# A change to a kernel

A Trainium2 kernel in raw Bass. Each change is traced through the code before it is run; then its result is given, and at the end why.

## The inputs

From the reference program:

~~~python
kernel_name = 'mk_flamingo_gated_d2_seqx_r4_7be636'
~~~

The reference program's inputs, by name, type and shape:

~~~text
x: float32 [16, 112, 256]
ctx_1024: float32 [16, 375, 256]
mask_BxS2_ik0: int32 [16, 375]
g_xattn: float32 [2]
g_ffn: float32 [2]
L0_xattn_ln_t_g: float32 [256]
L0_xattn_ln_t_b: float32 [256]
L0_xattn_ln_a_g: float32 [256]
L0_xattn_ln_a_b: float32 [256]
L0_xattn_Wq: float32 [256, 256]
L0_xattn_bq: float32 [256]
L0_xattn_Wk: float32 [256, 256]
L0_xattn_bk: float32 [256]
L0_xattn_Wv: float32 [256, 256]
L0_xattn_bv: float32 [256]
L0_xattn_ln_p_g: float32 [256]
L0_xattn_ln_p_b: float32 [256]
L0_ffn_router_DE: float32 [256, 8]
L0_ffn_w1_eDF: float32 [8, 256, 704]
L0_ffn_w3_eDF: float32 [8, 256, 704]
L0_ffn_w2_eFD: float32 [8, 704, 256]
L0_ffn_ws1_DF: float32 [256, 704]
L0_ffn_ws3_DF: float32 [256, 704]
L0_ffn_ws2_FD: float32 [704, 256]
L1_xattn_w1_w: float32 [256, 256]
L1_xattn_w1_b: float32 [256]
L1_xattn_w2_w: float32 [256, 512]
L1_xattn_w2_b: float32 [256]
L1_ffn_Wr: float32 [256, 8]
L1_ffn_rb: float32 [8]
L1_ffn_W1: float32 [8, 256, 512]
L1_ffn_W2: float32 [8, 512, 256]
L1_ffn_W3: float32 [8, 256, 512]
L1_ffn_Ws1: float32 [256, 512]
L1_ffn_Ws2: float32 [512, 256]
L1_ffn_Ws3: float32 [256, 512]
~~~

## The kernel

This version passes the check below. Parts that the changes do not touch are left out, as marked.

~~~python
from contextlib import ExitStack
import concourse.bass as bass
from concourse import mybir
F32 = mybir.dt.float32
I32 = mybir.dt.int32
ACT = mybir.ActivationFunctionType
ALU = mybir.AluOpType
AX_X = mybir.AxisListType.X
P = 128
NB, T, S, D = 16, 112, 375, 256
KD = D // P
SJ = 3
SR = S // SJ
SPLIT = 112
KV1 = 8
YR = 4
# ... lines 17 to 20 left out
E = 8
# ... lines 22 to 24 left out
GT = 4
GN = GT * T
FIRST, LAST = -4, NB + 5
VECTORS, SMALL = 6, 11
class Layer:
    def __init__(self, n, F, K):
        self.n, self.F, self.K = n, F, K
        self.FC = -(-F // P)
# ... lines 33 to 39 stand in the diff
    def rows(self, c):
        return min(P, self.F - c * P)
LAYERS = (Layer(0, 704, 1), Layer(1, 512, 2))
class Arena:
    def __init__(self, *parts):
        self.parts = [[t, a, b] for t, a, b in parts]
    def take(self, *shape):
        n = 1
        for s in shape:
            n *= s
        for part in self.parts:
            t, a, b = part
            if a + n <= b:
                part[1] = a + n
                v = t[:, a:a + n]
                if len(shape) == 2:
                    v = v.rearrange("p (a b) -> p a b", a=shape[0])
                if len(shape) == 3:
                    v = v.rearrange("p (a b c) -> p a b c", a=shape[0], b=shape[1])
                if len(shape) == 4:
                    v = v.rearrange("p (a b c d) -> p a b c d", a=shape[0], b=shape[1], c=shape[2])
                return v
        raise ValueError("arena is full")
class Count:
    def __init__(self, sem, start=0):
        self.sem, self.start = sem, start
    def at(self, value):
        return value + self.start if self.start else value
class Steps:
    def __init__(self, count):
        self.sem, self.n, self.base = count.sem if count else None, 0, 0
    def one(self):
        self.n += 1
        return 1
# ... lines 74 to 80 stand in the diff
    c = (part + 1) // 2
    return (c + 1) % 2 + (0 if part % 2 else 2)
def ups(l, g, c):
    return g * (l.FC - l.half(l.FC - 1)) + c + 1
# ... lines 85 to 92 left out
def flamingo(nc, x, ctx, mask, g_xattn, g_ffn, ln_t_g, ln_t_b, ln_a_g, ln_a_b, Wq, bq, Wk, bk, Wv, bv, ln_p_g,
# ... lines 94 to 99 left out
    with stack:
# ... lines 101 to 104 left out
        yg = [nc.dram_tensor(f"returned{l.n}", [NB * T * l.K + l.tiles * P, D], F32, kind="Internal").ap()
              for l in LAYERS]
        mask_rows = nc.dram_tensor("mask_rows", [NB, S], F32, kind="Internal").ap()
        xn_rows = [nc.dram_tensor(f"xn_rows{l.n}", [NB, T, D], F32, kind="Internal").ap() for l in LAYERS]
        WCOLS = LAYERS[0].F * 4 * E + LAYERS[0].FC * D * E
        W = sb("expert_weights", WCOLS)
        xs_t = sb("x_stream", NB * D)
        xnT_t = sb("xn_turned", KD * NB * T)
        R = sb("work", 7936)
        KT = sb("layer_constants", 1792)
# ... lines 115 to 118 left out
        xnT = xnT_t[:, :].rearrange("p (k n) -> p k n", k=KD)
        def expert_views(l):
            n13 = E * 4 * l.F
            gu = W[:, 0:n13].rearrange("p (e m k f) -> p e m k f", e=E, m=2, k=KD)
            back = W[:, n13:n13 + E * l.FC * D].rearrange("p (e c d) -> p e c d", e=E, c=l.FC)
            return gu, back
        wgu, wback = zip(*[expert_views(l) for l in LAYERS])
        l0, l1 = LAYERS
        used1 = E * 4 * l1.F + E * l1.FC * D
        spare = (((W, (E - 1) * 4 * l0.F, E * 4 * l0.F), (W, WCOLS - l0.FC * D, WCOLS)), ((W, used1, WCOLS),))
        f = Arena((fixed, 0, 800))
        ident = f.take(P)
        ones = f.take(P)
        before = f.take(T)
# ... lines 133 to 150 left out
        def both_layers(name, l, total):
            if name not in kept:
                kept[name] = sem(name)
            return Count(kept[name], total * l.n)
        def one_layer(kind, name, l):
            return Count(sem(f"{kind}{l.n}_{name}"))
# ... lines 157 to 160 left out
        A, B = [], []
        for l in LAYERS:
            a = Attn()
            ar = Arena((R, 0, 7936), *spare[l.n])
            a.kv_ring = 4 if l.n == 0 else KV1
            if l.n == 0:
# ... lines 167 to 173 stand in the diff
            if l.n == 0:
                ar = Arena(*spare[0])
                a.mask_add = ar.take(2, S)
            a.probs = ar.take(S)
            a.pT = ar.take(SJ, T)
            a.crossT = ar.take(KD, T)
            a.tT = ar.take(KD, T)
            a.qT = ar.take(2, KD, T)
            a.xt = ar.take(2, D)
            if l.n == 0:
                a.cross = ar.take(2, D)
            a.xn = ar.take(2, D)
            k = Arena((KT, 0, 1792))
            if l.n == 0:
                a.Aqk, a.Wv, a.gp, a.bp, a.vbias = k.take(KD, D), k.take(KD, D), k.take(D), k.take(D), k.take(D)
                tmp = Arena((xnT_t, 0, KD * NB * T))
                a.Wq_r, a.Wk_r, a.WqT, a.WkT = (tmp.take(KD, D) for _ in range(4))
                a.bvec = tmp.take(KD, P)
                a.vrow = tmp.take(D)
                a.mask_i = tmp.take(S).bitcast(I32)
# ... lines 194 to 200 stand in the diff
            a.setup_act = one_layer("a", "setup_act", l)
            a.setup_dve = one_layer("a", "setup_dve", l)
            a.dve_own = one_layer("a", "dve_own", l)
            a.dve_chain = one_layer("a", "dve_chain", l)
            if l.n == 0:
                a.x_done = one_layer("a", "x_done", l)
                a.mask_all = one_layer("a", "mask_all", l)
                a.mask_sum = one_layer("a", "mask_sum", l)
                a.mask_stored = one_layer("a", "mask_stored", l)
            else:
                a.y_in = [one_layer("a", f"y_in{u}", l) for u in range(YR)]
                a.xpart_done = one_layer("a", "xpart_done", l)
                a.xpart_read = one_layer("a", "xpart_read", l)
                a.x2_done = one_layer("a", "x2_done", l)
                a.b2_in = one_layer("a", "b2_in", l)
# ... lines 216 to 240 left out
            a.raw_in = [one_layer("a", f"raw_in{u}", l) for u in range(4 if l.n == 0 else KV1)]
# ... lines 242 to 245 left out
            if l.n == 0:
                m.midT_s = Arena((R, 0, 2688)).take(l.FC, GN)
                sar = Arena((R, 3072, 5888))
                m.ws_gu = sar.take(2, KD, 5 * P)
                m.ws_mix = sar.take(KD, P)
                m.ws_back = Arena((R, 6400, 7936)).take(l.FC, D)
                m.silu_s = [KT[:, 0:GN], R[:, 5888:5888 + GN]]
            else:
                far = Arena((W, used1 + 4096, WCOLS))
                m.ws_gu = far.take(2, KD, l.F)
                m.ws_back = far.take(l.FC, D)
                m.midT_s = far.take(l.FC, GN)
                silu2 = far.take(2, GN)
                m.silu_s = [silu2[:, 0], silu2[:, 1]]
                m.fin = Arena((R, 3840, 7936)).take(FR, 2, D)
            sar = Arena(*spare[0]) if l.n == 0 else Arena((R, 0, 7936), (W, used1, used1 + 4096))
# ... lines 262 to 264 left out
            early = m.ohc.rearrange("p n c -> p (n c)")
            (m.sel, m.eq, m.oh0, m.oh1, m.both, m.acc, m.acc2, m.tot, m.rank) = (
                early[:, j * NB * E:(j + 1) * NB * E].rearrange("p (b e) -> p b e", e=E) for j in range(9))
# ... lines 268 to 279 left out
            m.pad_i = sar.take(l.tiles).bitcast(I32)
            m.colf = sar.take(P)
            m.tcmp = sar.take(l.tiles, E)
            m.dest = sar.take(NB * l.K)
# ... lines 284 to 301 stand in the diff
            m.iota_done = one_layer("f", "iota_done", l)
            m.up_copied = one_layer("f", "up_copied", l)
            m.disp_sel = one_layer("f", "disp_sel", l)
            m.ranks_read = one_layer("f", "ranks_read", l)
            m.disp_pe = one_layer("f", "disp_pe", l)
            m.disp_ready = one_layer("f", "disp_ready", l)
            m.lk_ready = one_layer("f", "lk_ready", l)
            m.gate_ready = one_layer("f", "gate_ready", l)
            m.own_dve = one_layer("f", "own_dve", l)
            m.tab_ready = one_layer("f", "tab_ready", l)
            m.tab_done = one_layer("f", "tab_done", l)
            m.tab_read = one_layer("f", "tab_read", l)
            m.dest_done = one_layer("f", "dest_done", l)
            m.slots_ready = one_layer("f", "slots_ready", l)
            if l.n == 0:
                m.late_in = one_layer("f", "late_in", l)
# ... lines 318 to 324 stand in the diff
            m.up_done = both_layers("f_up_done", l, NB // GT * (l0.FC - 1))
            m.silu_ready = both_layers("f_silu_ready", l, NB // GT * l0.FC)
            m.mid_ready = both_layers("f_mid_ready", l, NB // GT * l0.FC)
            m.shared_done = both_layers("f_shared_done", l, NB // GT)
            m.shared_read = both_layers("f_shared_read", l, NB)
            m.gturn_done = both_layers("f_gturn_done", l, l0.tiles)
            m.gT_ready = both_layers("f_gT_ready", l, l0.tiles)
            m.mturn_done = both_layers("f_mturn_done", l, l0.tiles)
            m.midT_a = both_layers("f_midT_a", l, l0.tiles)
            m.rout_done = both_layers("f_rout_done", l, l0.tiles)
            m.y_ready = both_layers("f_y_ready", l, l0.tiles)
            m.rgate_done = both_layers("f_rgate_done", l, l0.tiles * l0.halves)
            m.rup_done = both_layers("f_rup_done", l, l0.tiles * l0.halves)
            m.rsilu_ready = both_layers("f_rsilu_ready", l, l0.tiles * l0.halves)
            m.rmid_ready = both_layers("f_rmid_ready", l, l0.tiles * l0.halves)
            m.g_in0 = both_layers("f_g_in0", l, 16 * len(range(0, l0.tiles, 4)))
            m.yscat0 = both_layers("f_yscat0", l, 16 * len(range(0, l0.tiles, 4)))
            m.g_in1 = both_layers("f_g_in1", l, 16 * len(range(1, l0.tiles, 4)))
            m.yscat1 = both_layers("f_yscat1", l, 16 * len(range(1, l0.tiles, 4)))
            m.g_in2 = both_layers("f_g_in2", l, 16 * len(range(2, l0.tiles, 4)))
            m.yscat2 = both_layers("f_yscat2", l, 16 * len(range(2, l0.tiles, 4)))
            m.g_in3 = both_layers("f_g_in3", l, 16 * len(range(3, l0.tiles, 4)))
            m.yscat3 = both_layers("f_yscat3", l, 16 * len(range(3, l0.tiles, 4)))
            B.append(m)
# ... lines 349 to 358 left out
        def load_expert(eng, l, e4, s):
            g_w, u_w, b_w = expert_w[l.n]
            gu = W[:, 0:E * 4 * l.F].rearrange("p (q f) -> p q f", f=l.F)
            q = l.FC * D // 4
            back = W[:, E * 4 * l.F:E * (4 * l.F + l.FC * D)]
# ... lines 364 to 366 left out
            full = l.F // P
            rows = b_w.rearrange("e f d -> (e f) d")
            eng.dma_start(back[:, bass.ds(e4 * q, full * D)].rearrange("p (c d) -> p c d", d=D),
                          rows[bass.ds(e4 * (l.F // 4), full * P), :].rearrange("(c p) d -> p c d", p=P)
                          ).then_inc(s.sem, 16)
            if full < l.FC:
                r = l.rows(full)
                eng.dma_start(back[0:r, bass.ds(e4 * q + full * D, D)], rows[bass.ds(e4 * (l.F // 4) + full * P, r), :]
                              ).then_inc(s.sem, 16)
        DMAS = [3 + (l.F % P > 0) for l in LAYERS]
# ... lines 377 to 386 left out
        def loop(body):
            for i in range(FIRST, LAST):
# ... lines 389 to 392 left out
        def load_shared(eng, l):
            a, m = A[l.n], B[l.n]
# ... lines 395 to 397 left out
            for k_, w in ((0, g_w), (1, u_w)):
                rows = w.rearrange("(k p) f -> p k f", p=P)
                full = l.F // P * P
                eng.dma_start(m.ws_gu[:, k_], rows[:, :, 0:full]).then_inc(m.shared_in.sem, 16)
                if full < l.F:
                    eng.dma_start(m.ws_mix[:, :, k_ * (l.F - full):(k_ + 1) * (l.F - full)], rows[:, :, full:l.F]
# ... lines 404 to 406 left out
            full = l.F // P
            eng.dma_start(m.ws_back[:, 0:full], b_w[0:full * P].rearrange("(c p) d -> p c d", p=P)
                          ).then_inc(m.back_in.sem, 16)
            if full < l.FC:
                eng.dma_start(m.ws_back[0:l.rows(full), full], b_w[full * P:l.F]).then_inc(m.back_in.sem, 16)
        def store(eng, j):
            eng.dma_start(out[j:j + 1].rearrange("a t d -> t (a d)"), tile_of(xs, j)).then_inc(B[1].out_done.sem, 16)
        block = stack.enter_context(nc.Block())
        @block.sync
        def _(sp):
            a = a0 = A[0]
            def x_load(lo, hi):
                sp.dma_start(xs[0:T, lo:hi], x[lo:hi].rearrange("b t d -> t b d")).then_inc(x_in[hi.bit_length() - 2], 16)
            def ctx_load(l, b):
                if not has(b):
                    return
                a = A[l.n]
                if l.n == 0:
                    if due(b - 3):
                        sp.wait_ge(a.normed.sem, a.normed.at(b - 3))
                    dst, landed = a.raw[:, b % 4], a.raw_in[b % 4]
                else:
                    if due(b + 1 - KV1):
                        sp.wait_ge(a.cross_done.sem, a.cross_done.at(b + 1 - KV1))
                    dst, landed = a.kv[:, kv_slot(l, b)], a.raw_in[b % KV1]
                rows = ctx[b].rearrange("(p j) d -> p (j d)", j=SJ)
                flat = dst.rearrange("p j d -> p (j d)")
                sp.dma_start(flat[0:SPLIT], rows[0:SPLIT]).then_inc(landed.sem, 16)
                sp.dma_start(flat[SPLIT:SR], rows[SPLIT:SR]).then_inc(landed.sem, 16)
            def mask_load(l, b):
# ... lines 437 to 439 left out
                if due(b - 1):
                    sp.wait_ge(a.max_ready.sem, a.max_ready.at(b - 1))
                row = mask_rows[bass.ds(b, 1), :].rearrange("a s -> (a s)")
                mask_in = (a.mask_in0, a.mask_in1)
                sp.dma_start(a.mask_add[0:T, b % 2], row.partition_broadcast(T)).then_inc(mask_in[b % 2].sem, 16)
            def y_load(b):
# ... lines 446 to 448 left out
                if due(b + 1 - YR):
                    sp.wait_ge(a.x2_done.sem, a.x2_done.at(b + 1 - YR))
                sp.dma_start(a.y[0:T, b % YR], yg[0][bass.ds(b * T, T), :]).then_inc(a.y_in[b % YR].sem, 16)
            def attention(l):
                if l.n == 0:
                    sp.dma_start(a0.Wq_r, Wq.rearrange("(k p) e -> p k e", p=P)).then_inc(a0.consts_in.sem, 16)
                    sp.dma_start(a0.Wk_r, Wk.rearrange("(k p) e -> p k e", p=P)).then_inc(a0.consts_in.sem, 16)
                    ctx_load(l, 0)
                    x_load(0, 2)
                    sp.dma_start(a0.mask_i[0:NB], mask).then_inc(a0.mask_all.sem, 16)
                    ctx_load(l, 1)
                    x_load(2, 4)
                    ctx_load(l, 2)
                    sp.wait_ge(a0.mask_sum.sem, a0.mask_sum.at(1))
                    sp.dma_start(mask_rows, a0.mask_f[0:NB]).then_inc(a0.mask_stored.sem, 16)
                    ctx_load(l, 3)
                    x_load(4, 8)
                    sp.wait_ge(a0.mask_stored.sem, a0.mask_stored.at(16))
                    mask_load(l, 0)
                    mask_load(l, 1)
                    x_load(8, 16)
                    for i in range(-1, NB):
                        ctx_load(l, i + 5)
# ... lines 472 to 479 stand in the diff
                        y_load(i + KV1)
                        if i > 0:
                            ctx_load(l, i + KV1 - 1)
            def experts(l):
                a, m = A[l.n], B[l.n]
                load_shared(sp, l)
                if l.n == 0:
                    for e in range(4, E - 1):
                        load_expert(sp, l, 4 * e, m.weights_in)
                if l.n == 0:
                    sp.wait_ge(m.slots_ready.sem, m.slots_ready.at(1))
                    load_expert(sp, l, 4 * (E - 1), m.late_in)
                sp.wait_ge(m.shared_done.sem, m.shared_done.at(l.early))
# ... lines 493 to 504 stand in the diff
            experts(LAYERS[0])
            attention(LAYERS[1])
            l, m = LAYERS[1], B[1]
            experts(LAYERS[1])
            def fin_load(j):
                if j >= NB:
                    return
                if j >= FR:
                    sp.wait_ge(m.fin_ready.sem, m.fin_ready.at(j - FR + 1))
                src = yg[1][0:2 * NB * T, :].rearrange("(k n) d -> n k d", k=2)[j * T:(j + 1) * T]
                sp.dma_start(m.fin[0:T, j % FR], src).then_inc(m.fin_in[j % FR].sem, 16)
            for j in range(FR):
                fin_load(j)
            for j in range(GT * l.early):
                fin_load(j + FR)
                sp.wait_ge(m.fin_ready.sem, m.fin_ready.at(j + 1))
                store(sp, j)
            for j in range(GT * l.early, NB):
                sp.wait_ge(m.shared_read.sem, m.shared_read.at(j + 1))
                store(sp, j)
            sp.wait_ge(m.out_done.sem, m.out_done.at(16 * NB))
        @block.scalar
        def _(act):
# ... lines 528 to 559 left out
            def attention(l):
                a = A[l.n]
                def body(i, u):
                    e = LOADS[l.n].get(i, E)
                    if e < E:
                        load_expert(act, l, 4 * e, B[l.n].weights_in)
# ... lines 566 to 648 left out
            def first_chunk(l, c):
                m = B[l.n]
# ... lines 651 to 654 left out
                nc.scalar.activation(m.silu_s[c % 2][0:r], ps[0:r, 0, 0:GN], ACT.Silu).then_inc(m.silu_ready.sem, 1)
                if l.half(c):
                    up = ps[r:2 * r, 0, 0:GN]
                else:
                    act.wait_ge(m.up_done.sem, m.up_done.at(c + 1))
                    up = ps[0:r, 1, 0:GN]
                nc.scalar.copy(m.midT_s[0:r, c], up).then_inc(m.up_copied.sem, 1)
            def gates(l):
                m = B[l.n]
# ... lines 664 to 666 left out
            def shared(l, late=False):
                a, m = A[l.n], B[l.n]
                def group(g):
                    for c in range(l.FC):
                        n = g * l.FC + c
                        r = l.rows(c)
                        act.wait_ge(m.gate_done.sem, m.gate_done.at(n + 1))
                        if due(n - 1):
                            act.wait_ge(m.mid_ready.sem, m.mid_ready.at(n - 1))
                        nc.scalar.activation(m.silu_s[c % 2][0:r], ps[0:r, c % 2, 0:GN], ACT.Silu
                                             ).then_inc(m.silu_ready.sem, 1)
                        if g == 1:
                            if l.half(c):
                                up = ps[r:2 * r, c % 2, 0:GN]
                            else:
                                act.wait_ge(m.up_done.sem, m.up_done.at(ups(l, g, c)))
                                up = ps[0:r, 2 + c % 2, 0:GN]
                            nc.scalar.copy(m.midT_s[0:r, c], up).then_inc(m.up_copied.sem, 1)
                        if g == 1 and c == 0:
                            gates(l)
                if late:
                    act.wait_ge(m.shared_done.sem, m.shared_done.at(l.early))
                    group(NB // GT - 1)
                    return
                act.wait_ge(a.cross_done.sem, a.cross_done.at(NB))
                act.wait_ge(a.final_done.sem, a.final_done.at(NB))
                for g in range(1, l.early):
                    group(g)
            def routed(l):
                m = B[l.n]
                C1 = 4
                def turn(i, u):
                    if has(i, l.tiles):
                        act.wait_ge(m.gturn_done.sem, m.gturn_done.at(i + 1))
                        nc.scalar.copy(m.gT[:, u % 2], ps[:, 2 if i < 2 else 4, 0:KD * P].rearrange("p (k t) -> p k t", k=KD)
                                       ).then_inc(m.gT_ready.sem, 1)
                def body(i, u):
                    if i == 0:
                        turn(1, 1)
                    if has(i, l.tiles):
                        for h in range(l.halves):
                            act.wait_ge(m.rgate_done.sem, m.rgate_done.at(i * l.halves + h + 1))
                            if h == 0:
                                if due(i * l.halves):
                                    act.wait_ge(m.rmid_ready.sem, m.rmid_ready.at(i * l.halves))
# ... lines 712 to 714 left out
                            nc.scalar.activation(m.silu[:, h * l.FH:(h + 1) * l.FH], ps[:, h, 0:l.FH], ACT.Silu, scale=scale
                                                 ).then_inc(m.rsilu_ready.sem, 1)
                    if i > 0:
                        turn(i + 1, u + 1)
                    if has(i, l.tiles):
                        act.wait_ge(m.mturn_done.sem, m.mturn_done.at(i + 1))
                        if due(i):
                            act.wait_ge(m.rout_done.sem, m.rout_done.at(i))
                        nc.scalar.copy(m.midT[:, 0:C1], ps[:, 5, :].rearrange("p (c t) -> p c t", c=C1)
                                       ).then_inc(m.midT_a.sem, 1)
                turn(0, 0)
                run_tiles(act, l, body, 0)
            setup(LAYERS[0])
# ... lines 728 to 733 stand in the diff
            attention(l)
            shared(l)
            routed(l)
            shared(l, late=True)
        @block.tensor
        def _(pe):
            mm = nc.tensor.matmul
            def setup(l):
# ... lines 742 to 749 left out
                pe.wait_ge(a.consts_in.sem, a.consts_in.at(32))
# ... lines 751 to 798 left out
            def attention(l):
                a = A[l.n]
                def body(i, u):
# ... lines 802 to 825 left out
                    if has(b):
# ... lines 827 to 829 left out
                        if l.n == 1:
                            landed = a.raw_in[b % KV1]
                            pe.wait_ge(landed.sem, landed.at(32 * (b // KV1 + 1)))
# ... lines 833 to 911 left out
            def first_chunk(l, c):
                a, m = A[l.n], B[l.n]
                r = l.rows(c)
                if c == 0:
                    pe.wait_ge(m.shared_in.sem, m.shared_in.at(32 + 32 * l.half(l.FC - 1)))
                    pe.wait_ge(a.kT_ready.sem, a.kT_ready.at(NB))
                    pe.wait_ge(a.xnT_ready.sem, a.xnT_ready.at(GT))
# ... lines 919 to 924 left out
                for half, done in ((0, m.gate_done), (1, m.up_done)):
# ... lines 926 to 928 left out
                    ins.then_inc(done.sem, 1)
            def both(l, g, c, bank):
                m = B[l.n]
                r = l.rows(c)
                for k in range(KD):
                    ins = mm(ps[0:2 * r, bank, 0:GN], m.ws_mix[:, k], xnT[:, k, g * GN:(g + 1) * GN],
                             start=(k == 0), stop=(k == KD - 1))
                ins.then_inc(m.gate_done.sem, 1)
            def ranks(l):
                m = B[l.n]
# ... lines 939 to 942 left out
            def table(l, part):
                m = B[l.n]
# ... lines 945 to 956 left out
            def back(l, g, c):
                a, m = A[l.n], B[l.n]
# ... lines 959 to 962 left out
                if c == 0 and g:
                    pe.wait_ge(m.shared_read.sem, m.shared_read.at(GT * g))
                pe.wait_ge(m.mid_ready.sem, m.mid_ready.at(g * l.FC + c + 1))
                r = l.rows(c)
                for j in range(GT):
                    ins = mm(ps[0:T, 4 + j, 0:D], m.midT_s[0:r, c, j * T:(j + 1) * T], m.ws_back[0:r, c],
                             start=(c == 0), stop=(c == l.FC - 1))
                    if c == l.FC - 1 and g >= l.early:
                        ins.then_inc(m.late_done.sem, 1)
                if c == l.FC - 1 and g < l.early:
                    ins.then_inc(m.shared_done.sem, 1)
            def chunk(l, g, c):
                m = B[l.n]
                n = g * l.FC + c
                r = l.rows(c)
                if l.half(c):
                    pe.wait_ge(m.silu_ready.sem, m.silu_ready.at(n - 1))
                    pe.wait_ge(m.mid_ready.sem, m.mid_ready.at(n - 1))
                    both(l, g, c, c % 2)
                    return
                for half, bank, free, done in ((0, c % 2, m.silu_ready, m.gate_done),
                                               (1, 2 + c % 2, m.mid_ready, m.up_done)):
                    pe.wait_ge(free.sem, free.at(n - 1))
                    if c == 1 and l.half(l.FC - 1):
                        pe.wait_ge(m.mid_ready.sem, m.mid_ready.at(n - 1))
                    if g == 1 and c == 0:
                        pe.wait_ge(m.silu_ready.sem, m.silu_ready.at(n))
                        pe.wait_ge(m.up_copied.sem, m.up_copied.at(n))
                    if g == 1 and c == 1:
                        pe.wait_ge(m.ranks_read.sem, m.ranks_read.at(2))
                    part = 2 * c - 3 if half == 0 else 2 * c - 2
                    if g == 2 and 0 <= part < 2 * l.K:
                        pe.wait_ge(m.tab_read.sem, m.tab_read.at(part + 1))
                    pe.nop(nofuse=True)
                    for k in range(KD):
                        ins = mm(ps[0:r, bank, 0:GN], m.ws_gu[:, half, k, c * P:c * P + r],
                                 xnT[:, k, bass.ds(g * GN, GN)], start=(k == 0), stop=(k == KD - 1))
                    ins.then_inc(done.sem, 1)
            def shared(l):
                a, m = A[l.n], B[l.n]
                for c in range(2, l.FC - 1):
                    back(l, 0, c)
                pe.wait_ge(a.logits_ready.sem, a.logits_ready.at(NB))
                pe.wait_ge(a.xnT_ready.sem, a.xnT_ready.at(NB))
                last = (0, l.FC - 1)
                for g in range(1, l.early):
                    for c in range(l.FC):
                        chunk(l, g, c)
                        if (g, c) == (1, 0):
                            ranks(l)
                        if (g, c) == (l.early - 1, l.FC - 1):
                            return
                        if g == 2 and 0 <= 2 * c - 1 < 2 * l.K:
                            table(l, 2 * c - 1)
                        back(l, *last)
# ... lines 1018 to 1033 stand in the diff
            def routed(l):
                m = B[l.n]
                g_in = (m.g_in0, m.g_in1, m.g_in2, m.g_in3)
                g = l.early - 1
                C1 = 4
                def turn(i, u):
                    if has(i, l.tiles):
# ... lines 1041 to 1048 left out
                        ins.then_inc(m.gturn_done.sem, 1)
                def body(i, u):
                    if i == 1:
                        pe.wait_ge(m.shared_read.sem, m.shared_read.at(GT * g + 1 + read_order(l).index(0)))
                    turn(i + 1, u + 1)
                    if has(i, l.tiles):
                        e = pe.value_load(tile_expert[0:1, bass.ds(i, 1)], min_val=0, max_val=E - 1)
                        pe.wait_ge(m.gT_ready.sem, m.gT_ready.at(i + 1))
                        for half, free, done in ((0, m.rsilu_ready, m.rgate_done), (1, m.rmid_ready, m.rup_done)):
                            for h in range(l.halves):
                                if h == 0:
                                    if due(i * l.halves):
                                        pe.wait_ge(free.sem, free.at(i * l.halves))
                                    else:
                                        last_free = (m.silu_ready, m.mid_ready)[half]
                                        pe.wait_ge(last_free.sem, last_free.at(l.early * l.FC))
                                        pe.wait_ge(m.gT_ready.sem, m.gT_ready.at(1 + half))
                                if i == 0 and h == 1:
                                    pe.wait_ge(m.mid_ready.sem, m.mid_ready.at(l.early * l.FC))
                                for k in range(KD):
                                    w = wgu[l.n][:, bass.ds(e, 1), half, k, h * l.FH:(h + 1) * l.FH]
                                    ins = mm(ps[:, 2 * half + h, 0:l.FH], m.gT[:, u % 2, k],
                                             w.rearrange("p a f -> p (a f)"), start=(k == 0), stop=(k == KD - 1))
# ... lines 1072 to 1077 stand in the diff
                            pe.wait_ge(m.shared_read.sem, m.shared_read.at(GT * l.early))
                        if due(i):
                            pe.wait_ge(m.midT_a.sem, m.midT_a.at(i))
                        if l.FC > C1:
                            if due(i):
                                pe.wait_ge(m.midT_d.sem, m.midT_d.at(i))
                        if due(i - 1):
                            pe.wait_ge(m.y_ready.sem, m.y_ready.at(i - 1))
                        for c in range(l.FC):
                            r = l.rows(c)
                            w = wback[l.n][0:r, bass.ds(e, 1), c, :].rearrange("p a d -> p (a d)")
                            ins = mm(ps[:, 7, 0:D], m.midT[0:r, c], w, start=(c == 0), stop=(c == l.FC - 1))
                        ins.then_inc(m.rout_done.sem, 1)
                    if has(i, l.tiles):
                        pe.wait_ge(m.rmid_ready.sem, m.rmid_ready.at((i + 1) * l.halves))
                        if due(i):
                            pe.wait_ge(m.midT_a.sem, m.midT_a.at(i))
                        for c in range(l.FC):
                            r = l.rows(c)
                            if i == 0 and c % C1 == 0:
                                j = read_order(l).index(1 + c // C1)
                                pe.wait_ge(m.shared_read.sem, m.shared_read.at(GT * g + 1 + j))
                            ins = nc.tensor.transpose(ps[0:r, 5 + c // C1, (c % C1) * P:(c % C1 + 1) * P],
                                                      m.mid[:, c * P:c * P + r], ident)
                        ins.then_inc(m.mturn_done.sem, 1)
                pe.wait_ge(m.mid_ready.sem, m.mid_ready.at(l.early * l.FC - 1))
                turn(0, 0)
                back(l, g, l.FC - 2)
                pe.wait_ge(m.weights_in.sem, m.weights_in.at(16 * DMAS[l.n] * (E - 1 + l.n)))
                if l.n == 0:
                    pe.wait_ge(m.late_in.sem, m.late_in.at(16 * DMAS[0]))
# ... lines 1109 to 1118 stand in the diff
            v_.memset(mv, 1.0).then_inc(init_dve, 1)
            v_.memset(uvar, 1.0).then_inc(init_dve, 1)
            def masks(a):
                dve.wait_ge(a.mask_all.sem, a.mask_all.at(16))
# ... lines 1123 to 1148 left out
            def attention(l):
# ... lines 1150 to 1152 left out
                lo = 4
                def body(i, u):
                    if l.n == 0 and isinstance(i, int):
                        if i == -3:
# ... lines 1157 to 1162 stand in the diff
                        if not roots:
                            return
                        dve.wait_ge(chain.sem, chain.total())
                        if n % 3 == 0:
# ... lines 1167 to 1199 left out
                    if has(b) and l.n == 1:
                        y_in = a.y_in[b % YR]
                        dve.wait_ge(y_in.sem, y_in.at(16 * (b // YR + 1)))
                        v_.scalar_tensor_tensor(tile_of(xs, b), a.y[0:T, b % YR], tanh_g[0:T, 2:3],
# ... lines 1204 to 1278 left out
                        v_.tensor_scalar(uvar[:, 5:6], mv[:, w, 5:6, 1], 1.0 + EPS, EPS * EPS, ALU.mult,
                                         ALU.add).then_inc(own.sem, own.one())
                    else:
                        v_.tensor_scalar(uvar, mv[:, w, :, 1], EPS, None, ALU.add).then_inc(own.sem, own.one())
# ... lines 1283 to 1288 stand in the diff
                    if l.n == 0:
                        if due(b - 1):
                            dve.wait_ge(a.x_done.sem, a.x_done.at(b - 1))
                        v_.scalar_tensor_tensor(a.cross[0:T, v % 2], ps[0:T, 7, 0:D], rinv[0:T, v:v + 1],
# ... lines 1293 to 1308 left out
            def results(l, g):
                m = B[l.n]
                tanh_f = tanh_g[0:T, 2 + l.n:3 + l.n]
                if g < l.early:
                    dve.wait_ge(m.shared_done.sem, m.shared_done.at(g + 1))
                for j in (read_order(l) if g == l.early - 1 else range(GT)):
                    xt = tile_of(xs, g * GT + j)
                    if g >= l.early:
                        dve.wait_ge(m.late_done.sem, m.late_done.at(j + 1))
                    v_.scalar_tensor_tensor(xt, ps[0:T, 4 + j, 0:D], tanh_f, xt, ALU.mult, ALU.add
                                            ).then_inc(m.shared_read.sem, 1)
            def middle(l, g, c):
                m = B[l.n]
                n = g * l.FC + c
                r = l.rows(c)
                dve.wait_ge(m.silu_ready.sem, m.silu_ready.at(n + 1))
                if (g, c) == (2, 0):
                    dve.wait_ge(m.shared_done.sem, m.shared_done.at(2))
                if not l.half(c):
                    dve.wait_ge(m.up_done.sem, m.up_done.at(ups(l, g, c)))
                up = ps[r:2 * r, c % 2, 0:GN] if l.half(c) else ps[0:r, 2 + c % 2, 0:GN]
                v_.tensor_tensor(m.midT_s[0:r, c], m.silu_s[c % 2][0:r], up, ALU.mult
                                 ).then_inc(m.mid_ready.sem, 1)
            def dispatch(l):
                a, m = A[l.n], B[l.n]
# ... lines 1334 to 1503 left out
            def shared(l):
                for g in range(2, l.early):
                    for c in range(l.FC):
                        middle(l, g, c)
                        if c == 0:
                            results(l, g - 1)
                        for part in (2 * c - 1, 2 * c):
                            if g == 2 and 0 <= part < 2 * l.K:
                                found_part(l, part)
                                if part == 2 * l.K - 1:
                                    slots(l)
            def routed(l):
                m = B[l.n]
                def out(i, u):
                    if has(i, l.tiles):
                        u = u % 4
                        dve.wait_ge(m.rout_done.sem, m.rout_done.at(i + 1))
# ... lines 1521 to 1525 left out
                        v_.tensor_copy(m.yo[:, u % 2], ps[:, 7, 0:D]).then_inc(m.y_ready.sem, 1)
                def body(i, u):
                    if has(i, l.tiles):
                        for h in range(l.halves):
                            dve.wait_ge(m.rsilu_ready.sem, m.rsilu_ready.at(i * l.halves + h + 1))
                            dve.wait_ge(m.rup_done.sem, m.rup_done.at(i * l.halves + h + 1))
# ... lines 1532 to 1534 left out
                            mid, silu = (v[:, h * l.FH:(h + 1) * l.FH] for v in (m.mid, m.silu))
                            if l.n == 0:
                                v_.scalar_tensor_tensor(mid, ps[:, 2 + h, 0:l.FH], m.gslot[:, bass.ds(i, 1)], silu,
                                                        ALU.mult, ALU.mult).then_inc(m.rmid_ready.sem, 1)
                            else:
                                v_.tensor_tensor(mid, silu, ps[:, 2 + h, 0:l.FH], ALU.mult).then_inc(m.rmid_ready.sem, 1)
# ... lines 1541 to 1543 left out
                    if has(i, l.tiles) and l.FC > 4:
                        dve.wait_ge(m.mturn_done.sem, m.mturn_done.at(i + 1))
                        if due(i):
                            dve.wait_ge(m.rout_done.sem, m.rout_done.at(i))
                        v_.tensor_copy(m.midT[:, 4], ps[:, 6, 0:P])
                        r = l.rows(5)
                        v_.tensor_copy(m.midT[0:r, 5], ps[0:r, 6, P:2 * P]).then_inc(m.midT_d.sem, 1)
# ... lines 1551 to 1579 left out
            results(l, NB // GT - 1)
        @block.gpsimd
        def _(pool):
# ... lines 1583 to 1603 left out
            def attention(l):
                a = A[l.n]
                def body(i, u):
# ... lines 1607 to 1614 left out
                    if 0 <= i - DRAIN < l.FC:
                        middle(l, 0, i - DRAIN, 0)
                loop(body)
            def middle(l, g, c, copied):
                m = B[l.n]
                r = l.rows(c)
                pool.wait_ge(m.silu_ready.sem, m.silu_ready.at(g * l.FC + c + 1))
                pool.wait_ge(m.up_copied.sem, m.up_copied.at(copied + c + 1))
                g_.tensor_tensor(m.midT_s[0:r, c], m.silu_s[c % 2][0:r], m.midT_s[0:r, c], ALU.mult
                                 ).then_inc(m.mid_ready.sem, 1)
            def dispatch(l):
                a, m = A[l.n], B[l.n]
# ... lines 1627 to 1635 left out
                for c in range(l.FC):
                    middle(l, 1, c, l.FC)
                pool.wait_ge(m.slots_ready.sem, m.slots_ready.at(1))
            def routed(l):
                m = B[l.n]
# ... lines 1641 to 1643 left out
                def gather(i):
                    if i >= l.tiles:
                        return
                    if i >= 4:
                        pool.wait_ge(m.gturn_done.sem, m.gturn_done.at(i - 3))
# ... lines 1649 to 1654 left out
                for i in range(l.tiles):
                    gather(i + 4)
                    pool.wait_ge(m.y_ready.sem, m.y_ready.at(i + 1))
                    pool.nop(nofuse=True)
                    g_.indirect_dma_start(out=yg[l.n][:, :],
                                          out_offset=bass.IndirectOffsetOnAxis(ap=slot_dest[:, i:i + 1], axis=0),
                                          in_=m.yo[:, i % 2], in_offset=None).then_inc(yscat[i % 4].sem, 16)
# ... lines 1662 to 1669 stand in the diff
                    pool.wait_ge(a.setup_dve.sem, a.setup_dve.at(1))
                attention(l)
                dispatch(l)
                routed(l)
# ... lines 1674 to 1680 left out
def kernel(**inputs):
# ... lines 1682 to 1696 left out
    got = tuple(r.results[0][f"out_{i}_dram"] for i in range(len(_OUTS)))
    return got[0]
~~~

## The check

Each version is built for the chip and then run in the instruction-level simulator with its race detector on. The run must end, and the outputs must be finite and agree with the reference within bounds. A version can fail by a data race, a semaphore race, a deadlock, NaN or inf, wrong values, a read of memory that it has not written, or a refusal by the build. The simulator fills memory that was never written with NaN and refuses most reads of bytes that still belong to an earlier tile. The race detector takes semaphore waits and drains, with what follows from them, as order. Queue order serves between TensorE's matmuls and transposes, except in the row-tile case below; on another engine it does not order a compute instruction's write after an earlier compute instruction's read, whatever the distance. It also counts as data races, when nothing orders them, two engines on one PSUM bank and 32-partition quadrant, reads included; two matmuls from different row tiles of one tiling mode into one bank and quadrant; and two Pool instructions in which different Q7 cores both read or both write the same 16 partitions, the cores being counted from each operand's start partition. A wait on an engine's compute instruction covers its earlier compute instructions. Most reads of SBUF or PSUM bytes last written under another tensor's name are refused, padding included.

## Change 1, to the kernel above

~~~diff
--- before.py
+++ after.py
@@ -33,7 +33,7 @@
         self.tiles = NB * T * K // P + E - 1
         self.halves = -(-F // 512)
         self.FH = F // self.halves
-        self.early = NB // GT - n
+        self.early = NB // GT - 1
         self.loop_hi = 4 + (self.tiles - 4) // 4 * 4
     def half(self, c):
         return self.rows(c) <= P // 2
@@ -74,7 +74,7 @@
     def total(self):
         return self.n if isinstance(self.base, int) else self.base + self.n
 def kv_slot(l, b):
-    return b % 4 if l.n == 0 else (4, 6, 7, 5, 0, 1, 2, 3)[b % KV1]
+    return b % 4 if l.n == 0 else (2, 3, 4, 0, 1, 5, 6, 7)[b % KV1]
 def read_order(l):
     return (1, 2, 0, 3) if l.n == 0 else (1, 0, 2, 3)
 def table_bank(part):
@@ -167,7 +167,7 @@
                 a.kv = ar.take(a.kv_ring, SJ, D)
                 a.raw = ar.take(4, SJ, D)
             else:
-                a.y = ar.take(YR, D)
+                a.y = Arena((W, used1 + 4096 + 2 * KD * l.F + l.FC * D, WCOLS)).take(YR, D)
                 ar = Arena((R, YR * D, 7936 - KV1 * SJ * D), *spare[l.n])
                 a.kv = Arena((R, 7936 - KV1 * SJ * D, 7936)).take(KV1, SJ, D)
             a.kT = ar.take(2, KD, S)
@@ -194,7 +194,7 @@
                 a.mask_f = tmp.take(S)
             else:
                 a.w1T, a.w2T, a.b2 = k.take(KD, D), k.take(2 * KD, D), k.take(D)
-                tmp = Arena((xnT_t, 0, KD * NB * T))
+                tmp = Arena((W, used1 + 4096, WCOLS))
                 a.w1_r, a.w2_r = tmp.take(KD, D), tmp.take(KD, 2 * D)
             a.consts_in = one_layer("a", "consts_in", l)
             a.setup_pe = one_layer("a", "setup_pe", l)
@@ -284,18 +284,24 @@
             m.rev_i, m.thr_i, m.tile_i, m.dest_i = (sar.take(n).bitcast(I32) for n in (E, 14, l.tiles, NB * l.K))
             m.col_i = m.tcmp.rearrange("p a b -> p (a b)")[:, 0:P].bitcast(I32)
             if l.n == 0:
-                rar = Arena((R, 0, 2688), (R, 3072, 5888))
-                m.g = [R[:, 2688:2944], KT[:, 448:704], KT[:, 704:960], KT[:, 1024:1280]]
+                m.g = [R[:, 2688:2944], KT[:, 448:704], KT[:, 704:960], KT[:, 960:1216]]
                 m.gslot = R[:, 2944:2944 + l.tiles]
+                m.gT = Arena((KT, 1216, 1792)).take(2, KD, P)
+                done = (NB // GT - 1) * GN
+                rar = Arena((xnT_t, 0, done))
+                m.midT, m.yo = rar.take(l.FC, P), rar.take(2, D)
+                m.silu = Arena((xnT_t, NB * T, NB * T + done)).take(l.F)
+                m.mid = m.silu
             else:
                 rar = Arena((R, 0, 7936))
                 g4 = rar.take(4, D)
                 m.g = [g4[:, u] for u in range(4)]
-            m.gT = rar.take(2, KD, P)
-            m.silu = rar.take(l.F)
-            m.mid = rar.take(l.F)
-            m.midT = rar.take(l.FC, P)
-            m.yo = rar.take(2, D)
+                m.gT = rar.take(2, KD, P)
+                m.silu = rar.take(l.F)
+                m.mid = rar.take(l.F)
+                m.midT = rar.take(l.FC, P)
+                m.yo = rar.take(2, D)
+            m.late_done = one_layer("f", "late_done", l)
             m.weights_in = one_layer("f", "weights_in", l)
             m.shared_in = one_layer("f", "shared_in", l)
             m.back_in = one_layer("f", "back_in", l)
@@ -318,7 +324,6 @@
                 m.midT_d = one_layer("f", "midT_d", l)
             else:
                 m.fin_in = [one_layer("f", f"fin_in{u}", l) for u in range(FR)]
-                m.late_done = one_layer("f", "late_done", l)
                 m.fin_ready = one_layer("f", "fin_ready", l)
                 m.out_done = one_layer("f", "out_done", l)
             m.gate_done = both_layers("f_gate_done", l, NB // GT * l0.FC)
@@ -472,8 +477,13 @@
                         if i >= 0:
                             mask_load(l, i + 2)
                 else:
+                    m = B[0]
                     for b in range(YR):
                         y_load(b)
+                    sp.wait_ge(m.up_done.sem, m.up_done.at(NB // GT * (LAYERS[0].FC - 1)))
+                    for b in range(3):
+                        ctx_load(l, b)
+                    sp.wait_ge(m.late_done.sem, m.late_done.at(GT))
                     for b in range(3, KV1):
                         ctx_load(l, b)
                     for i in range(YR - KV1, NB):
@@ -493,12 +503,9 @@
                 yscat = (m.yscat0, m.yscat1, m.yscat2, m.yscat3)
                 if l.n == 0:
                     b = A[1]
+                    sp.wait_ge(m.rout_done.sem, m.rout_done.at(l.tiles))
                     sp.dma_start(b.w1_r, w1_w.rearrange("(k p) d -> p k d", p=P)).then_inc(b.consts_in.sem, 16)
                     sp.dma_start(b.w2_r, w2_w.rearrange("(k p) f -> p k f", p=P)).then_inc(b.consts_in.sem, 16)
-                sp.wait_ge(m.gturn_done.sem, m.gturn_done.at(l.tiles - 2))
-                if l.n == 0:
-                    for b in range(3):
-                        ctx_load(LAYERS[1], b)
                 for u in range(4):
                     sp.wait_ge(yscat[u].sem, yscat[u].at(16 * len(range(u, l.tiles, 4))))
             attention(LAYERS[0])
@@ -728,6 +735,7 @@
             attention(LAYERS[0])
             shared(LAYERS[0])
             routed(LAYERS[0])
+            shared(LAYERS[0], late=True)
             act.wait_ge(B[0].rout_done.sem, B[0].rout_done.at(LAYERS[0].tiles))
             a1, l = A[1], LAYERS[1]
             setup(l)
@@ -1018,16 +1026,25 @@
                         if g == 2 and 2 * c < 2 * l.K:
                             table(l, 2 * c)
                         last = (g, c)
+            def routed_read(l):
+                m = B[l.n]
+                pe.wait_ge(m.rsilu_ready.sem, m.rsilu_ready.at(l.tiles * l.halves))
+                pe.wait_ge(m.rmid_ready.sem, m.rmid_ready.at(l.tiles * l.halves))
             def shared_late(l):
                 a, m = A[l.n], B[l.n]
-                pe.wait_ge(m.rsilu_ready.sem, m.rsilu_ready.at(l.tiles * l.halves))
-                pe.wait_ge(m.rmid_ready.sem, m.rmid_ready.at(l.tiles * l.halves))
+                g = NB // GT - 1
+                if l.n == 1:
+                    routed_read(l)
+                    chunk(l, g, 0)
                 pe.wait_ge(m.gT_ready.sem, m.gT_ready.at(l.tiles))
                 pe.wait_ge(m.midT_a.sem, m.midT_a.at(l.tiles))
-                pe.wait_ge(m.y_ready.sem, m.y_ready.at(l.tiles))
-                g = NB // GT - 1
+                if l.n == 0:
+                    pe.wait_ge(m.midT_d.sem, m.midT_d.at(l.tiles))
                 for c in range(l.FC):
-                    chunk(l, g, c)
+                    if c:
+                        chunk(l, g, c)
+                    if c == 1:
+                        pe.wait_ge(m.y_ready.sem, m.y_ready.at(l.tiles))
                     if c:
                         back(l, g, c - 1)
                 back(l, g, l.FC - 1)
@@ -1072,6 +1089,9 @@
                                 ins.then_inc(done.sem, 1)
                     if i == 0:
                         back(l, g, l.FC - 1)
+                    if i == l.tiles and l.n == 0:
+                        routed_read(l)
+                        chunk(l, NB // GT - 1, 0)
                     if has(i - 1, l.tiles):
                         e = pe.value_load(tile_expert[0:1, bass.ds(i - 1, 1)], min_val=0, max_val=E - 1)
                         if i == 1:
@@ -1109,10 +1129,12 @@
                 run_tiles(pe, l, body, 0)
             for l in LAYERS:
                 setup(l)
+                if l.n:
+                    pe.wait_ge(B[0].shared_read.sem, B[0].shared_read.at(NB))
                 attention(l)
                 shared(l)
                 routed(l)
-            shared_late(LAYERS[1])
+                shared_late(l)
         @block.vector
         def _(dve):
             v_ = nc.vector
@@ -1157,6 +1179,8 @@
                             weights_before(a)
                         if i == -2:
                             weights_after(a)
+                    if l.n == 1:
+                        late_shared(i)
                     roots = not isinstance(i, int) or FIRST < i <= NB + 3
                     w, w1 = u % 2, (u - 1) % 2
                     def newton(n):
@@ -1283,6 +1307,11 @@
                     dve.wait_ge(own.sem, own.total())
                     v_.tensor_scalar(guess.bitcast(I32), uvar.bitcast(I32), -0.5, float(0x5f1ffff9), ALU.mult,
                                      ALU.add).then_inc(chain.sem, chain.one())
+                def late_shared(i):
+                    for c in ((0, 1), (2,), (3, 4, 5))[i - FIRST] if i - FIRST < 3 else ():
+                        middle(LAYERS[0], NB // GT - 1, c)
+                    if i == FIRST + 2:
+                        results(LAYERS[0], NB // GT - 1)
                 def final(b, v):
                     dve.wait_ge(a.final_done.sem, a.final_done.at(b + 1))
                     dve.wait_ge(own.sem, own.total())
@@ -1662,8 +1691,6 @@
             for l in LAYERS:
                 if l.n == 1:
                     a = A[1]
-                    pool.wait_ge(B[0].shared_done.sem, B[0].shared_done.at(NB // GT))
-                    pool.wait_ge(a.consts_in.sem, a.consts_in.at(32))
                     pool.dma_start(a.b2, w2_b.partition_broadcast(P)).then_inc(a.b2_in.sem, 16)
                     pool.wait_ge(a.b2_in.sem, a.b2_in.at(16))
                     g_.tensor_scalar(a.b2, a.b2, tanh_g[:, 1:2], None, ALU.mult).then_inc(a.setup_dve.sem, 1)
~~~

### Trace

1. The hunks, in order.
 - `early` becomes `NB // GT - 1` = 3 for both layers (layer 0 had 4).
 - `kv_slot` for layer 1 is permuted to (2, 3, 4, 0, 1, 5, 6, 7).
 - Layer 1's `a.y` moves from `R` to `W`, and `w1_r`/`w2_r` move from `xnT_t` to `W`.
 - Layer 0's routed buffers (`g`, `gT`, `midT`, `yo`, `silu`) move to `KT` and `xnT_t`, and `mid` becomes an alias of `silu`.
 - `late_done` exists for both layers.
 - SP's ctx loads for layer 1 now wait on `up_done` and `late_done`. Its constants wait on `rout_done`, and the `gturn_done` wait goes.
 - ACT gets `shared(LAYERS[0], late=True)`.
 - PE gets `routed_read`, a reordered `shared_late` run per layer, and a `shared_read` wait before attention 1.
 - DVE gets `late_shared` in attention 1, for i = -4, -3, -2.
 - Pool loses its waits on `shared_done` and `consts_in` before the `b2` load.

2. Sizes. Layer 0 has FC = 6, tiles = 21, halves = 2. Layer 1 has FC = 4, tiles = 35. `used1` = 16384 + 8192 = 24576 and WCOLS = 22528 + 12288 = 34816.
 - `KT`: `silu_s[0]` takes 0–448, `g` takes 448–1216 and `gT` takes 1216–1728 of 1792.
 - `xnT_t`: `done` = 1344. `midT` 768 + `yo` 512 = 1280 fits, and `silu` 704 fits. Group 3's columns (1344–1792, and the same range in the second half) stay intact for the late group.
 - `a.y` takes `W` 31744–32768 and `w1_r`/`w2_r` take 28672–30208. All of it fits.

3. With `mid` aliasing `silu`, can ACT write tile i's Silu while PE still transposes tile i-1? ACT's body for i-1 ends with `act.wait_ge(m.mturn_done.sem, m.mturn_done.at(i + 1))`, which covers tile i-1's transposes before body i starts. DVE's product is elementwise in place after `rsilu_ready`. This closes.

4. Do the `kv` slots of layer 1 overwrite live layer 0 data? Slot s starts at `R` 1792 + 768s. Slots 2, 3, 4 are 3328–5632, inside `ws_gu` (3072–5632). They are loaded after `up_done` reaches 4*5 = 20, so every `ws_gu` matmul is finished; chunk 5 reads `ws_mix` at 5632. The other slots wait for `late_done` = 4, which follows the last reads of `midT_s`, `silu_s[1]`, `ws_mix` and `ws_back`. Ordered.

5. Pool's `b2` load writes `KT` 1536–1792, over part of `gT[1]`. Pool has already waited `y_ready.at(21)`. That follows `rout_done` 21, and PE issued the `gT` matmuls earlier; the Trainium skill's TensorE page says matmuls complete in program order. The removed waits are not needed for these bytes.

6. `w1_r`/`w2_r` and `a.y` lie over expert weights of layer 0. SP waits `rout_done.at(21)` first, so those weights have been read. Layer 1's `midT_s` starts at 31744, on `a.y`. Whether the first ACT copy follows the last `a.y` read depends on lines left out, so it stays open.

7. PE's late group 0. `chunk(l, 3, 0)` uses banks 0 and 2 after `rsilu_ready` and `rmid_ready` reach 42. `back` uses banks 4–7 after `gT_ready`, `midT_a`, `midT_d` and `y_ready` at 21. Chunk 4 (n = 22) needs `mid_ready` 21, that is middle 2, which DVE issues at i = -3. So `up_done` 20 can be reached if DVE does not wait for attention 1's PE work at i = -4 or -3; those stages are left out. PE's setup banks for layer 1 are left out too.

8. What does `early` = 3 do to semaphores shared by both layers? `m.shared_done = both_layers("f_shared_done", l, NB // GT)` is unchanged. One semaphore serves both layers, and layer 1's `Count` has start 4, so `at(v)` = v + 4. The increments come from `back`:
 `if c == l.FC - 1 and g < l.early: ins.then_inc(m.shared_done.sem, 1)`.
 Before the change layer 0 had g = 0..3, which gave 4. Now g = 3 takes the other branch, `g >= l.early`, and increments `late_done`. Layer 0 ends with `shared_done` = 3.

9. Are other shared counts affected? `shared_read` still gets 16, since `results(LAYERS[0], 3)` runs in `late_shared`. `gate_done` and `mid_ready` still total 24 and `up_done` 20. Only `shared_done` falls short. The diff removes Pool's `shared_done.at(NB // GT)` = 4 wait, but the start offset keeps that same 4.

10. Layer 0's own waits still pass: DVE's `at(g + 1)` for g ≤ 2 and its `at(2)` in `middle`, and SP's and ACT's `at(3)`, need at most 3.

11. Layer 1 by hand. Group 0's back brings the value to 3 + 1 = 4. DVE's `results(l, 0)` waits `shared_done.at(1)` = 5. The fifth increment is back of group 1, chunk 3. But `back(l, 1, 0)` first waits `shared_read.at(GT * 1)` = 4 + 16 = 20, and the value is 16 until `results(l, 0)` runs. DVE waits for PE and PE waits for DVE.

12. Could another line supply the missing increment? Every printed increment of `shared_done` is the one in `back`. Even if the pair got past step 11, the total over both layers is 3 + 3 = 6. SP's `experts(1)` waits `shared_done.at(l.early)` = 7, and so does ACT's `shared(l, late=True)`. Neither can ever be met.

13. Weighing. The moved buffers close on `mturn_done`, `rout_done`, `up_done` and `late_done`. What is open in steps 6 and 7 rests on unseen lines. The short `shared_done` count is certain on every schedule, so the forecast is a hang in layer 1's shared expert: DVE at 5 with the value at 4, PE at `shared_read` 20 with the value at 16.

Verdict before the run: it deadlocks (chance of passing: 4 in 100).

### Result

The version deadlocked.

~~~text
DeadlockException: Deadlock detected!
simulate(): machine quiescent with 17 timeline(s) still parked — deadlock:
  core 0 I-12972: parked on SemWait { wait: SyncWait { sync_type: semaphore, id: 165, ant_name: Some("f_shared_done"), wait_mode: sem_ge_imm, wait_value: Some(5), wait_reg: None }, receive_overhead_ns: 7 }
  core 0 I-13794: parked on SemWait { wait: SyncWait { sync_type: semaphore, id: 163, ant_name: Some("f_silu_ready"), wait_mode: sem_ge_imm, wait_value: Some(31), wait_reg: None }, receive_overhead_ns: 8 }
  core 0 I-1574: parked on SemWait { wait: SyncWait { sync_type: semaphore, id: 161, ant_name: Some("f_gate_done"), wait_mode: sem_ge_imm, wait_value: Some(31), wait_reg: None }, receive_overhead_ns: 4 }
[cut]
~~~

## Trying a fix

Step 8 of the trace found this fault and step 11 its cycle. The message shows `f_shared_done` parked at 5, layer 1's `at(1)` with start 4, while layer 0 delivers only 3. The start must become layer 0's new total, `l0.early`.

~~~diff
--- before.py
+++ after.py
@@ -331,5 +331,5 @@
             m.silu_ready = both_layers("f_silu_ready", l, NB // GT * l0.FC)
             m.mid_ready = both_layers("f_mid_ready", l, NB // GT * l0.FC)
-            m.shared_done = both_layers("f_shared_done", l, NB // GT)
+            m.shared_done = both_layers("f_shared_done", l, l0.early)
             m.shared_read = both_layers("f_shared_read", l, NB)
             m.gturn_done = both_layers("f_gturn_done", l, l0.tiles)
~~~

With start 3, layer 1's waits ask for 4, 5 and 6, and `back` supplies 3 + 3 = 6 in all. Layer 0's waits keep start 0, and its group 3 stays on `late_done`. No space or other shared total moves. What remains is a fault hidden behind the hang: a left-out wait that uses the old total, or a race of the moved `a.y` or the late routed buffers. The printed lines show none, so a pass is the likelier end. Chance of passing: 80 in 100.

The patched version passed the check.

The pass confirms that the start offset was the whole fault for the simulator: the deadlock is gone, and no second fault showed behind it. It does not show how a chip behaves, since the patched version was not run on one. The patch cures the fault, because each layer 1 wait now counts increments that `back` makes. It adds no wait and gives up no part of the change.

## Why change 1 failed

The deciding rule comes from the code: a `wait_ge` never ends when an increment that it needs comes only after it or is never made. Before the change, layer 0's four groups all incremented `shared_done`, so `NB // GT` was both their number and the start. A chip would hang too; the Trainium skill's hang page lists unsatisfiable semaphore waits as a cause. Not run on a chip.

The trace in hindsight. The forecast was right. Step 8 decided it, by setting the unchanged start against layer 0's three increments; steps 11 and 12 hold as well, on the cycle and on the total. Steps 1 and 2 are wrong on a detail of layer 0's `m.g`: `g[0]` stays in `R` at 2688–2944, `g[1]`, `g[2]` and `g[3]` were in `KT` already, and only `g[3]` moves, inside `KT`, so `KT` 448–1216 holds three of the four. The verdict does not rest on it. The call to `results(l, 0)` stands in left-out lines, so step 11 assumes where it sits; the parked wait bears it out. Steps 6 and 7 left doubts open on unseen lines: the reuse of `a.y`'s columns, DVE's early stages and PE's setup banks. The patched version keeps those lines and passed the check, which settles them for the simulator only.

To carry over. When a change moves increments from a semaphore that two phases share to another one, recount what the first phase now leaves and compare it with the start offset that the second phase's waits add.
